# A change to a kernel

A Trainium2 kernel in raw Bass for eight cores. Each change is traced through the code before it is run; then its result is given, and at the end why.

## The inputs

From the reference program:

~~~python
kernel_name = 'mk_seq_postln_d1_jaxref_1024_8173a2'
def setup_inputs(seed: int = 0):
    np.random.seed(seed)
    _w = jnp.asarray
    def _L0_attn_setup():
        import jax, jax.numpy as jnp
        import numpy as np
        B, S, D_IN = (2, 2048, 1024)
        H, D_HEAD = (16, 64)
        key = jax.random.key(seed)
        k1, k2, k3 = jax.random.split(key, 3)
        x = jax.random.normal(k1, (B, S, D_IN), dtype=jnp.float32)
        kernel = jax.random.normal(k2, (3, H, D_IN, D_HEAD), dtype=jnp.float32) * np.float32(np.sqrt(2.0 / D_IN))
        WO = jax.random.normal(k3, (1, H * D_HEAD, D_IN), dtype=jnp.float32) * np.float32(np.sqrt(2.0 / (H * D_HEAD)))
        return {'x': x, 'kernel': kernel, 'WO': WO}
    _L0_attn_in = _L0_attn_setup()
    def _L0_ffn_setup():
        import jax, jax.numpy as jnp
        import numpy as np
        DIM = 1024
        def _reference_tuple_inner(x, W_r, W_k, W_v, mu_r, mu_k):
            B, T, C = x.shape
            x_prev = jnp.concatenate([jnp.zeros((B, 1, C), x.dtype), x[:, :-1, :]], axis=1)
            xr = mu_r * x + (1.0 - mu_r) * x_prev
            xk = mu_k * x + (1.0 - mu_k) * x_prev
            r = jax.nn.sigmoid(jnp.einsum('btc,dc->btd', xr, W_r))
            k = jnp.einsum('btc,dc->btd', xk, W_k)
            k_act = jnp.square(jax.nn.relu(k))
            out = r * jnp.einsum('btc,dc->btd', k_act, W_v)
            new_state = x[:, -1, :]
            return (out, new_state)
        key = jax.random.key(seed)
        ks = jax.random.split(key, 6)
        B, T, C = (8, 2048, DIM)
        x = jax.random.normal(ks[0], (B, T, C), dtype=jnp.float32)
        s = 1.0 / np.sqrt(C)
        W_r = jax.random.uniform(ks[1], (C, C), jnp.float32, -s, s)
        W_k = jax.random.uniform(ks[2], (C, C), jnp.float32, -s, s)
        W_v = jax.random.uniform(ks[3], (C, C), jnp.float32, -s, s)
        mu_r = jax.random.uniform(ks[4], (C,), jnp.float32)
        mu_k = jax.random.uniform(ks[5], (C,), jnp.float32)
        return {'x': x, 'W_r': W_r, 'W_k': W_k, 'W_v': W_v, 'mu_r': mu_r, 'mu_k': mu_k}
    _L0_ffn_in = _L0_ffn_setup()
    _d = {
        "L0_attn_x": _L0_attn_in["x"],
        "L0_attn_kernel": _L0_attn_in["kernel"],
        "L0_attn_WO": _L0_attn_in["WO"],
        "L0_ffn_W_r": _L0_ffn_in["W_r"],
        "L0_ffn_W_k": _L0_ffn_in["W_k"],
        "L0_ffn_W_v": _L0_ffn_in["W_v"],
        "L0_ffn_mu_r": _L0_ffn_in["mu_r"],
        "L0_ffn_mu_k": _L0_ffn_in["mu_k"],
    }
    _x0 = _d["L0_attn_x"]
    _d["L0_attn_x"] = jax.random.normal(jax.random.fold_in(jax.random.key(seed), 1), (16, 2048, 1024), dtype=_x0.dtype)
    del _x0
    return _d
~~~

## The kernel

This version passes the check below. Parts that the changes do not touch are left out, as marked.

~~~python
import contextlib
import numpy as np
import ml_dtypes
import concourse.bass as bass
import concourse.mybir as mybir
from concourse.bass_utils import run_bass_kernel_spmd
F32 = mybir.dt.float32
BF16 = mybir.dt.bfloat16
AF = mybir.ActivationFunctionType
ALU = mybir.AluOpType
D = 1024
S = 2048
NSEQ = 2
NCH = 8
QT = 512
NT = S // QT
NU = NSEQ * NT
NHP = 8
NKT = S // 128
NB = 64
JB = 8
NR = 6
VW = 192
YW = QT + 4
SCALE = 1.0 / 65536.0
EPS = 1e-5
WK, WV, WQ, WO, FR, FK, FV = range(7)
WEIGHT = {"K": WK, "V": WV, "Q": WQ, "WO": WO, "R": FR, "FK": FK, "FV": FV}
GROUPS = ("K", "V", "Q", "WO", "R", "FK", "FV", "ST")
SPLIT = (0, 1, 4, 5, 6, 7)
FULL = 2
def span(h):
    return (0, QT) if h == FULL else (h * 256, h * 256 + 256)
def parts_of(grp):
    kind = grp[0]
    if kind == "K":
        return [(kind, 2 * grp[2] + grp[4], grp[1])]
    if kind == "V":
        return [(kind, 2 * grp[2], grp[1]), (kind, 2 * grp[2] + 1, grp[1])]
    if kind == "ST":
        return []
    return [(kind, grp[2], grp[1], grp[3] if len(grp) > 3 else FULL)]
# ... lines 43 to 67 left out
def halves_of(grp):
    _, u, oc, h = grp
    return (FULL,) if u not in SPLIT else (0, 1) if h == FULL else (h,)
def pieces(h):
    return 8 if h == FULL else 4
def plan():
    order = []
    now = {"pe": 0.0, "act": 0.0, "dve": 0.0}
    at = {}
    part, bank_of = {}, {}
    bank, banks_used = [0.0, 0.0], [0]
    later = []
    side, chain = [], []
    def dve(ready, cost):
        now["dve"] = max(now["dve"], ready + 0.1) + cost
        return now["dve"]
    def act(ready, cost):
        now["act"] = max(now["act"], ready + 0.1) + cost
        return now["act"]
    def weight(grp):
        return 0.5 if grp[0] == "V" or len(grp) > 3 and grp[0] != "V" and grp[-1] != FULL and grp[0] != "K" else 1.0
    def quarter(s, q):
        if s == 0 and q == 0:
            out = []
            for tb in range(4):
                out += [("K", s, q, tb, 0), ("K", s, q, tb, 1)]
                if tb == 0:
                    out += [("Q", 0, 0), ("Q", 0, 1)]
                out += [("V", s, q, tb, tt) for tt in range(4)]
            return out
        return [("K", s, q, tb, i) for i in range(2) for tb in range(4)] + [
            ("V", s, q, tb, tt) for tb in range(4) for tt in range(4)]
# ... lines 100 to 117 left out
        elif kind in ("R", "FK"):
# ... lines 119 to 124 left out
        return max(at[x] for x in need)
    def out_of(tok):
        _, u, w, h, i = tok
        if w == 1 and (h != FULL or i % 2):
            p = i // 2 if h == FULL else i
            order.append(("OUT", u, h, p))
            if u < NU - 1:
                order.append(("XF", u + 1, p))
                at["XF", u + 1] = now["dve"] + 9.0
# ... lines 134 to 163 left out
    def piece(queue):
# ... lines 165 to 187 left out
        if kind == "R":
            bank[b] = act(now["pe"], 0.62 if short == 1 else 0.4)
            at[grp] = act(now["act"], 1.4 if short == 1 else 0.85)
        elif kind == "ST":
            at[grp] = bank[b] = now["pe"]
            if grp[3] == 1:
                norm(grp[1], grp[2], grp[4])
        else:
            free = 0.68 if short == 1 else 0.44
            cost = {"K": 0.0, "V": 0.0, "Q": 0.0, "WO": 0.95, "FK": 0.62, "FV": 1.55}[kind]
            if u == NU - 1:
                cost = {"FK": 0.7, "FV": 0.62}.get(kind, 0.0)
            bank[b] = dve(max(now["pe"], at["R", u, grp[2], grp[3]] if kind == "FV" else 0.0), free)
            now["dve"] += cost * (1.0 if short == 1 or kind == "V" else 0.65)
            at[grp] = now["dve"]
            if u == NU - 1 and kind in ("WO", "FV") and grp[2] % 2:
                order.append(("SQ", u, 0 if kind == "WO" else 1, grp[2] - 1, grp[3]))
                at[grp] = act(now["dve"], 1.3)
        if grp == ("Q", NT - 1, 7):
            order.append(("X", 1, NT - 1))
            at["X", 1, NT - 1] = now["pe"] + 13
        flush()
    def begun(queue):
        return bool(queue) and (0 < part.get(queue[0], 0) or queue[0][0] == "ST" and queue[0][3] == 1)
    def there(queue):
        if not queue:
            return False
        r = ready(queue[0])
        return r is not None and r <= now["pe"]
    def until(goal):
        while goal not in at:
            if any(tok == goal and all(x in at for x in need) for tok, need, _ in later):
                flush(goal)
                continue
            for queue in (chain, side):
                if begun(queue):
                    break
            else:
                queue = side if goal in side else chain
                if not queue or ready(queue[0]) is None:
                    flush(next(tok for tok, need, _ in later if all(x in at for x in need)))
                    continue
            piece(queue)
    waiting = []
    def product():
        u, b = waiting.pop(0)
        hp, j = divmod(b, JB)
        if j == 0:
            now["pe"] = max(now["pe"], at.get("pv", 0.0))
        now["pe"] = max(now["pe"], at["exp", u, b]) + 0.98
        order.append(("P", u, b))
        at["P", u, b] = now["pe"]
        if j == JB - 1:
            if hp:
                until(("NM", u, hp - 1))
            elif u:
                until(("NM", u - 1, 7))
            order.append(("N", u, hp))
            at["pv"] = dve(now["pe"], 1.4)
            at["rec", u, hp] = act(at["pv"], 1.85)
            need = [("rec", u, hp)]
            if u:
                need.append(("WO", u - 1, 7, 1 if u - 1 in SPLIT else FULL))
            later.append((("NM", u, hp), need, 1.4))
    order += [("init",)]
    for p in range(4):
        order.append(("XF", 0, p))
    at["XF", 0] = 0.0
    side += quarter(0, 0) + [("Q", 0, oc) for oc in (2, 3)]
    for q in (1, 2, 3):
        side += quarter(0, q)
        if q < 3:
            side += [("Q", 0, oc) for oc in (2 * q + 2, 2 * q + 3)]
    for u in range(NU):
        s, t = divmod(u, NT)
        nq = [("Q", u + 1, oc) for oc in range(8)] if u < NU - 1 else []
        if u == 3:
            for x in range(NT - 1):
                order.append(("X", 1, x))
                at["X", 1, x] = now["pe"] + 12 * (x + 1)
            side += quarter(1, 0) + nq[0:2] + quarter(1, 1) + nq[2:]
        elif u == 4:
# ... lines 270 to 272 left out
        for b in range(NB):
            hp, j = divmod(b, JB)
            if j == 0:
                until(("Q", u, hp))
# ... lines 277 to 282 left out
            done = 0.0
            end = at["exp", waiting[0][0], waiting[0][1]] if waiting else now["pe"]
            while True:
                flush()
# ... lines 287 to 291 left out
                elif there(chain):
                    queue = chain
                elif there(side) and (done < pace or early):
                    queue = side
                else:
                    break
                if not early and (done >= quota or queue is side and done >= max(pace, 1.0)):
                    break
                done += weight(queue[0])
# ... lines 301 to 307 left out
            if waiting:
                product()
            waiting.append((u, b))
            if b == 0 and u:
                chain += chain_of(u - 1)
# ... lines 313 to 321 left out
def ordinals(order):
    seen, n = {}, {}
    for tok in order:
        seen[tok[0]] = seen.get(tok[0], 0) + 1
        n[tok] = seen[tok[0]]
    return n
def banks(order):
    place, before, had = {}, {}, [None, None]
    turn = 0
    for tok in order:
# ... lines 332 to 340 left out
def weight_loads(order):
    first, last, end = {}, {}, {}
    for i, tok in enumerate(order):
# ... lines 344 to 349 left out
    for key, (begin, grp) in first.items():
# ... lines 351 to 355 left out
        for key, slot in zip(keys, slots):
            old = holds[slot]
            assert old is None or end[old] < begin
            holds[slot] = key
            loads[key] = (slot, old, last[old] if old else None, key[:2] not in seen, grp)
            seen.add(key[:2])
    return loads
def build_nc():
    nc = bass.Bass("TRN2", target_bir_lowering=False, dynamic_dma_scratch_size=8192)
    xT = nc.dram_tensor("xT", [NSEQ, D, S], F32, kind="ExternalInput")
    wts = nc.dram_tensor("wts", [7, 8, 128, 1024], F32, kind="ExternalInput")
    mus = nc.dram_tensor("mus", [128, 18], F32, kind="ExternalInput")
    outT = nc.dram_tensor("outT", [NSEQ, D, S], F32, kind="ExternalOutput")
    wsc = nc.dram_tensor("wsc", [7, 8, 128, 1024], BF16, kind="Internal")
    order = plan()
    n = ordinals(order)
    place, before = banks(order)
# ... lines 373 to 375 left out
    for key, (slot, old, after, fresh, grp) in loads.items():
        room.setdefault(after, []).append(key)
        begins.setdefault(grp, []).append(key)
        from_input[key] = (from_input[old] if old else 0) + fresh
        from_copy[key] = (from_copy[old] if old else 0) + (not fresh)
    with contextlib.ExitStack() as ctx:
        sbt = lambda name, shape, dt: ctx.enter_context(nc.sbuf_tensor(name, shape, dt))
        pst = lambda name, shape: ctx.enter_context(nc.psum_tensor(name, shape, F32))
        sem = lambda name: ctx.enter_context(nc.semaphore(name))
        KTB = sbt("ktb", [128, NHP * S], BF16)
        VTB = sbt("vtb", [128, NKT * NHP * VW], BF16)
        XTB = sbt("xtb", [128, NT * NCH * QT], BF16)
        WR = sbt("wr", [128, NR * 1024], BF16)
        QTB = sbt("qtb", [128, NCH * QT], BF16)
        PB = sbt("pb", [128, 2 * 2048], BF16)
        ABA = sbt("aba", [128, NCH * QT], BF16)
        XKA = sbt("xka", [128, NCH * QT], BF16)
        XRA = sbt("xra", [128, NCH * QT], BF16)
        RG = sbt("rg", [128, NCH * QT], BF16)
        Y1 = sbt("y1", [128, NCH * YW], F32)
        SA = [sbt("sa0", [128, QT], F32), sbt("sa1", [128, QT], F32)]
        SB = [sbt("sb0", [128, QT], F32), sbt("sb1", [128, QT], F32)]
        TA = [sbt("ta0", [128, QT], F32), sbt("ta1", [128, QT], F32)]
        TB = [sbt("tb0", [128, QT], F32), sbt("tb1", [128, QT], F32)]
        DN = sbt("dn", [128, QT], F32)
        SF = sbt("sf", [128, QT], F32)
        REST = sbt("rest", [128, 16], F32)
        SG = sbt("sg", [128, QT], F32)
        LNM = sbt("lnm", [128, QT], F32)
        RST = sbt("rst", [128, QT], F32)
        ONES = sbt("ones", [128, 128], BF16)
        MUS = sbt("musb", [128, 18], F32)
        SQ = [pst("psa", [128, 1024]), pst("psb", [128, 1024])]
        PVA = pst("pspva", [128, 512])
        PVB = pst("pspvb", [128, 512])
        BANK = [pst("psg0", [128, 512]), pst("psg1", [128, 512])]
        mus_in = sem("mus_in")
        x_in = [sem(f"x_in{t}") for t in range(NT)]
        xf_in = [sem(f"xf_in{p}") for p in range(4)]
        y_out = [sem(f"y_out{p}") for p in range(4)]
        wts_in = [sem(f"wts_in{i}") for i in range(NR)]
        wsc_in = [sem(f"wsc_in{i}") for i in range(NR)]
        wsc_out = [sem(f"wsc_out{i}") for i in range(NR)]
        mm_done = {kind: sem(f"{kind}_mm") for kind in GROUPS}
        S_mm, P_mm = sem("S_mm"), sem("P_mm")
        exp_done, R_ev, R_done = sem("exp_done"), sem("R_ev"), sem("R_done")
        rec_done, rstd_done, a_step = sem("rec_done"), sem("rstd_done"), sem("a_step")
        sq_done, scaled_done = sem("sq_done"), sem("scaled_done")
        const_set = sem("const_set")
        K_ev, V_ev, Q_ev, WO_ev = sem("K_ev"), sem("V_ev"), sem("Q_ev"), sem("WO_ev")
        FK_ev, kact_done, FV_ev = sem("FK_ev"), sem("kact_done"), sem("FV_ev")
        mean_ev, var_ev = sem("mean_ev"), sem("var_ev")
        pva_ev, pvb_ev, norm_done = sem("pva_ev"), sem("pvb_ev"), sem("norm_done")
        ysq_done, y2sq_done, apply_done = sem("ysq_done"), sem("y2sq_done"), sem("apply_done")
        mix_done, y2_done, v_step = sem("mix_done"), sem("y2_done"), sem("v_step")
        def ch(buf, k, c0=0, c1=QT):
            return buf[:, k * QT + c0:k * QT + c1]
        def y1c(j, c0=0, c1=QT, shift=0):
            return Y1[:, j * YW + 4 + c0 - shift:j * YW + 4 + c1 - shift]
        def ch2(buf, k, c0, c1):
            return bass.AP(buf, k * QT + c0, [[NCH * QT, 128], [QT, 2], [1, c1 - c0]])
        def y1c2(j, c0, c1, shift=0):
            return bass.AP(Y1, j * YW + 4 + c0 - shift, [[NCH * YW, 128], [YW, 2], [1, c1 - c0]])
        def twice(buf, c0, c1):
            return bass.AP(buf, c0, [[QT, 128], [0, 2], [1, c1 - c0]])
        def both(buf, w):
            return bass.AP(buf, 0, [[QT, 128], [w, 2], [1, w]])
        def k_act(u, oc, c0=0, c1=QT):
            return ch(XTB if u in SPLIT else XRA, oc, c0, c1)
        def freed(tok):
            kind = tok[0]
            if kind == "ST":
                return (mean_ev if tok[3] == 0 else var_ev), n["LN", tok[1], tok[2], tok[4]]
            ev = {"K": K_ev, "V": V_ev, "Q": Q_ev, "WO": WO_ev, "R": R_ev, "FK": FK_ev, "FV": FV_ev}
            return ev[kind], n[tok]
        with nc.Block() as block:
            @block.tensor
            def _(pe):
                def mm(out, lhsT, rhs, start, stop, tp=None):
                    return pe.matmul(out, lhsT, rhs, start=start, stop=stop, tile_position=tp,
                                     skip_group_check=True)
                for tok in order:
                    kind = tok[0]
                    if kind == "mm":
                        _, grp, k0, k1 = tok
                        kind = grp[0]
# ... lines 462 to 473 left out
                        wb = [loads[key][0] * 1024 for key in parts_of(grp)]
                        if kind == "K" or kind == "V":
                            _, s, q, tb, i = grp
                            if k0 == 0:
# ... lines 478 to 502 left out
                        else:
# ... lines 504 to 506 left out
                            if k0 == 0:
                                if kind == "Q":
                                    pe.wait_ge(x_in[u % NT], 16 * (u // NT + 1))
                                elif kind == "WO" and oc == 0:
                                    pe.wait_ge(norm_done, n["NM", u, NHP - 1])
                                elif kind in ("R", "FK") and oc == 0:
                                    for x in halves_of(grp):
# ... lines 514 to 516 left out
                            for k in range(k0, k1):
                                if kind == "Q":
                                    src = XTB[:, ((u % NT) * NCH + k) * QT:((u % NT) * NCH + k + 1) * QT]
                                elif kind == "FV":
                                    src = k_act(u, k, c0, c1)
                                else:
                                    src = ch({"WO": ABA, "R": XRA, "FK": XKA}[kind], k, c0, c1)
                                last = mm(out[:, 0:c1 - c0], WR[:, wb[0] + k * 128:wb[0] + (k + 1) * 128], src,
                                          k == 0, k == 7)
                        if k1 == 8:
                            last.then_inc(mm_done[kind], 1)
                    elif kind == "S":
                        _, u, b = tok
                        s, t = divmod(u, NT)
                        hp, j = divmod(b, JB)
                        if j == 0:
                            pe.wait_ge(Q_ev, n["Q", u, hp])
                        if t == 0 and j % 2 == 0:
                            pe.wait_ge(K_ev, n["K", s, hp // 2, j // 2, hp % 2])
                        for e in range(2):
                            if n[tok] > 1:
                                pe.wait_ge(exp_done, 2 * (n[tok] - 2) + e + 1)
                            c = hp * S + (2 * j + e) * 128
                            mm(SQ[e][:, 0:512], KTB[0:64, c:c + 128],
                               QTB[0:64, hp * QT:(hp + 1) * QT], True, True, tp=(0, 0))
                            mm(SQ[e][:, 512:1024], KTB[64:128, c:c + 128],
                               QTB[64:128, hp * QT:(hp + 1) * QT], True, True, tp=(64, 0)).then_inc(S_mm, 1)
                    elif kind == "P":
                        _, u, b = tok
                        s, t = divmod(u, NT)
                        hp, j = divmod(b, JB)
                        g = n["S", u, b]
                        if u == 0 and b == 0:
                            pe.wait_ge(const_set, 1)
                        pe.wait_ge(exp_done, 2 * g)
                        if j % 2 == 0 and t == 0:
                            pe.wait_ge(V_ev, n["V", s, hp // 2, j // 2, 3])
                        pb = ((g - 1) % 2) * 2048
                        heads = n["N", u, hp] - 1
                        for half, pv in ((0, PVA), (1, PVB)):
                            if j == 0 and heads:
                                pe.wait_ge(pvb_ev if half else pva_ev, heads)
                            for e in range(2):
                                kt = 2 * j + e
                                c = (kt * NHP + hp) * VW + 64 * half
                                last = mm(pv[:, :], VTB[:, c:c + 128],
                                          PB[:, pb + 1024 * e + 512 * half:pb + 1024 * e + 512 * half + 512],
                                          kt == 0, kt == NKT - 1)
                        last.then_inc(P_mm, 1)
            @block.scalar
            def _(act):
                step = 0
                act.wait_ge(mus_in, 16)
                for tok in order:
                    kind = tok[0]
                    if kind == "S":
                        g = n[tok]
                        pb = ((g - 1) % 2) * 2048
                        if g > 2:
                            act.wait_ge(P_mm, g - 2)
                        for e in range(2):
                            act.wait_ge(S_mm, 2 * (g - 1) + e + 1)
                            act.activation(PB[:, pb + 1024 * e:pb + 1024 * (e + 1)], SQ[e][:, :], AF.Exp,
                                           scale=SCALE).then_inc(exp_done, 1)
                    elif kind == "N":
                        i = n[tok] % 2
                        if n[tok] > 1:
                            act.wait_ge(norm_done, n[tok] - 1)
                        act.wait_ge(pva_ev, n[tok])
                        act.activation(DN[0:64, :], TA[i][64:128, :], AF.Ln)
                        act.wait_ge(pvb_ev, n[tok])
                        act.activation(DN[64:128, :], TB[i][0:64, :], AF.Ln).then_inc(a_step, 1)
                        step += 1
                        act.wait_ge(a_step, step)
                        act.activation(DN[:, :], DN[:, :], AF.Exp, scale=-1.0).then_inc(rec_done, 1)
                    elif kind == "LN":
                        _, u, w, h = tok
                        c0, c1 = span(h)
                        act.wait_ge(var_ev, n[tok])
                        act.activation(RST[:, c0:c1], RST[:, c0:c1], AF.Ln, bias=MUS[:, 16:17]).then_inc(a_step, 1)
                        step += 1
                        act.wait_ge(a_step, step)
                        act.activation(RST[:, c0:c1], RST[:, c0:c1], AF.Exp, scale=-0.5).then_inc(rstd_done, 1)
                    elif kind == "R":
                        _, u, oc, h = tok
                        act.wait_ge(mm_done["R"], n[tok])
                        if n[tok] > 1:
                            act.wait_ge(R_done, n[tok] - 1)
                        c0, c1 = span(h)
                        w = c1 - c0
                        act.activation(SG[:, 0:w], BANK[place[tok]][:, 0:w], AF.Exp, scale=-1.0).then_inc(R_ev, 1)
                        act.wait_ge(R_ev, n[tok])
                        act.activation(SG[:, 0:w], SG[:, 0:w], AF.Ln, bias=MUS[:, 17:18]).then_inc(a_step, 1)
                        step += 1
                        act.wait_ge(a_step, step)
                        act.activation(ch(RG, oc, c0, c1), SG[:, 0:w], AF.Exp, scale=-1.0).then_inc(R_done, 1)
                    elif kind == "SQ":
                        _, u, w, oc, h = tok
# ... lines 615 to 617 left out
                        else:
                            act.wait_ge(y2_done, n["FV", u, oc + 1, h])
                        act.activation(ch2(RG, oc, c0, c1), y1c2(oc, c0, c1), AF.Copy).then_inc(a_step, 1)
                        step += 1
                        act.wait_ge(a_step, step)
                        act.activation(ch2(XKA, oc, c0, c1), ch2(RG, oc, c0, c1), AF.Square).then_inc(sq_done, 1)
                    elif kind == "MX" and tok[1] == NU - 1:
                        _, u, to, h, i = tok
                        c0, c1 = span(h)
                        act.wait_ge(apply_done, n["AP", u, 0, h, i])
                        act.wait_ge(mix_done, n[tok] - 2)
                        for e in range(2):
                            j = 2 * i + e
                            col = j + (8 if to == "FK" else 0)
                            inst = act.activation(SB[n[tok] % 2][:, e * 256:e * 256 + 256], y1c(j, c0, c1), AF.Copy,
                                                  scale=MUS[:, col:col + 1])
                        inst.then_inc(scaled_done, 1)
            @block.vector
            def _(dve):
                steps = [0]
                def own(inst):
                    steps[0] += 1
                    inst.then_inc(v_step, 1)
                    return steps[0]
                def settle(at=None):
                    dve.wait_ge(v_step, steps[0] if at is None else at)
                last_mix = {tok[1]: tok for tok in order if tok[0] == "MX"}
                own(dve.memset(Y1[:, 0:4], 0.0))
                own(dve.memset(ONES[:, :], 1.0 / 1024.0))
                own(dve.memset(bass.AP(VTB, 64, [[NKT * NHP * VW, 128], [VW, NKT * NHP], [1, 64]]), 1.0))
                settle()
                dve.engine_nop().then_inc(const_set, 1)
                dve.wait_ge(mus_in, 16)
                own(dve.tensor_scalar(REST[:, :], MUS[:, 0:16], -1.0, 1.0, ALU.mult, ALU.add))
                settle()
                def squares(oc, h, done):
                    c0, c1 = span(h)
                    if h == FULL:
                        rg, xka, y = ch(RG, oc), ch(XKA, oc), y1c(oc)
                    else:
                        rg, xka, y = ch2(RG, oc - 1, c0, c1), ch2(XKA, oc - 1, c0, c1), y1c2(oc - 1, c0, c1)
                    own(dve.tensor_copy(rg, y))
                    settle()
                    dve.tensor_tensor(xka, rg, rg, ALU.mult).then_inc(done, 1 if h == FULL else 2)
                for tok in order:
                    kind = tok[0]
                    if kind == "K":
# ... lines 665 to 667 left out
                        if s:
                            dve.wait_ge(S_mm, 2 * n["S", NT - 1, hp * JB + JB - 1])
                        dve.tensor_copy(KTB[:, hp * S + tb * QT: hp * S + (tb + 1) * QT],
                                        BANK[place[tok]][:, :]).then_inc(K_ev, 1)
                    elif kind == "V":
                        _, s, q, tb, tt = tok
                        dve.wait_ge(mm_done["V"], n[tok])
                        if s:
                            dve.wait_ge(P_mm, n["P", NT - 1, (2 * q + 1) * JB + JB - 1])
                        elif tok == ("V", 0, 0, 0, 0):
                            dve.wait_ge(const_set, 1)
                        c = ((tb * 4 + tt) * NHP + 2 * q) * VW
                        src = BANK[place[tok]]
                        dve.tensor_copy(
                            bass.AP(VTB, c, [[NKT * NHP * VW, 128], [VW, 2], [128, 2], [1, 64]]),
                            src[:, 0:256].rearrange("p (a b c) -> p a b c", a=2, b=2)).then_inc(V_ev, 1)
                    elif kind == "Q":
                        _, u, oc = tok
                        dve.wait_ge(mm_done["Q"], n[tok])
                        if u:
                            dve.wait_ge(S_mm, 2 * n["S", u - 1, oc * JB + JB - 1])
                        dve.tensor_copy(ch(QTB, oc), BANK[place[tok]][:, :]).then_inc(Q_ev, 1)
                    elif kind == "N":
                        _, u, hp = tok
                        i = n[tok] % 2
                        dve.wait_ge(P_mm, n["P", u, hp * JB + JB - 1])
                        dve.tensor_copy(TA[i][:, :], PVA[:, :]).then_inc(pva_ev, 1)
                        dve.tensor_copy(TB[i][:, :], PVB[:, :]).then_inc(pvb_ev, 1)
                    elif kind == "NM":
                        _, u, hp = tok
                        i = n["N", u, hp] % 2
                        dve.wait_ge(rec_done, n["N", u, hp])
                        if u:
                            dve.wait_ge(mm_done["WO"], n["WO", u - 1, 7, 1 if u - 1 in SPLIT else FULL])
                        dve.tensor_tensor(ABA[0:64, hp * QT:(hp + 1) * QT], TA[i][0:64, :], DN[0:64, :], ALU.mult)
                        dve.tensor_tensor(ABA[64:128, hp * QT:(hp + 1) * QT], TB[i][64:128, :], DN[64:128, :],
                                          ALU.mult).then_inc(norm_done, 1)
                    elif kind == "WO":
                        _, u, oc, h = tok
                        c0, c1 = span(h)
                        dve.wait_ge(mm_done["WO"], n[tok])
                        if oc % 2 == 0 and h != 1:
                            dve.wait_ge(xf_in[oc // 2], 16 * (u + 1))
                        dve.tensor_tensor(y1c(oc, c0, c1), BANK[place[tok]][:, 0:c1 - c0], y1c(oc, c0, c1),
                                          ALU.add).then_inc(WO_ev, 1)
                        if u < NU - 1 and (oc % 2 or h == FULL):
                            dve.wait_ge(WO_ev, n[tok])
                            squares(oc, h, ysq_done)
                    elif kind == "LN":
# ... lines 717 to 722 left out
                        dve.wait_ge(mean_ev, n[tok])
                        own(dve.tensor_tensor(RST[:, c0:c1], LNM[:, c0:c1], LNM[:, c0:c1], ALU.mult))
                        settle()
                        dve.scalar_tensor_tensor(RST[:, c0:c1], RST[:, c0:c1], -1.0,
                                                 BANK[sq][:, o0:o0 + c1 - c0], ALU.mult, ALU.add).then_inc(var_ev, 1)
                    elif kind == "AP":
                        _, u, w, h, i = tok
                        c0, c1 = span(h)
                        if i == 0:
                            dve.wait_ge(rstd_done, n["LN", u, w, h])
                        if n[tok] > 2:
                            dve.wait_ge(apply_done, n[tok] - 2)
# ... lines 735 to 737 left out
                        else:
                            sa, y = both(sa, 256), y1c2(2 * i, c0, c1)
                            mean, rstd = twice(LNM, c0, c1), twice(RST, c0, c1)
                        own(dve.tensor_tensor(sa, y, mean, ALU.subtract))
                        settle()
                        dve.tensor_tensor(y, sa, rstd, ALU.mult).then_inc(apply_done, 1)
                    elif kind == "MX":
                        _, u, to, h, i = tok
                        c0, c1 = span(h)
                        out, col = (XRA, 0) if to == "R" else (XKA, 8)
                        if i == 0 and h != 1 and u % NT == 0 and to == ("FK" if u in SPLIT else "R"):
                            own(dve.memset(bass.AP(Y1, 3, [[NCH * YW, 128], [YW, 8], [1, 1]]), 0.0))
                            settle()
                        sb = SB[n[tok] % 2]
                        if u < NU - 1:
                            dve.wait_ge(apply_done, n["AP", u, 0, h, i])
                            if n[tok] > 2:
                                dve.wait_ge(mix_done, n[tok] - 2)
# ... lines 756 to 773 left out
                        if tok == last_mix.get(u):
                            own(inst)
                            settle()
                            inst = dve.tensor_copy(
                                bass.AP(Y1, 3, [[NCH * YW, 128], [YW, 8], [1, 1]]),
                                bass.AP(Y1, QT + 3, [[NCH * YW, 128], [YW, 8], [1, 1]]))
                        inst.then_inc(mix_done, 1)
                    elif kind == "FK":
                        _, u, oc, h = tok
                        c0, c1 = span(h)
                        src = BANK[place[tok]][:, 0:c1 - c0]
                        dve.wait_ge(mm_done["FK"], n[tok])
                        tmp = SF[:, 0:c1 - c0]
                        if n[tok] > 1:
                            dve.wait_ge(kact_done, n[tok] - 1)
                        if oc == 0:
                            dve.wait_ge(mix_done, n["MX", u, "FK", h, pieces(h) - 1])
                        dve.tensor_single_scalar(tmp, src, 0.0, ALU.max).then_inc(FK_ev, 1)
                        dve.wait_ge(FK_ev, n[tok])
                        dve.tensor_tensor(k_act(u, oc, c0, c1), tmp, tmp, ALU.mult).then_inc(kact_done, 1)
                    elif kind == "FV":
                        _, u, oc, h = tok
# ... lines 796 to 804 left out
                        dve.tensor_tensor(SF[:, 0:w], ch(RG, oc, c0, c1), BANK[place[tok]][:, 0:w],
                                          ALU.mult).then_inc(FV_ev, 1)
                        dve.wait_ge(FV_ev, n[tok])
                        dve.tensor_tensor(y1c(oc, c0, c1), SF[:, 0:w], y1c(oc, c0, c1), ALU.add).then_inc(y2_done, 1)
                        if u < NU - 1 and (oc % 2 or h == FULL):
                            dve.wait_ge(y2_done, n[tok])
                            squares(oc, h, y2sq_done)
            @block.sync
            def _(sp):
                def load(key):
                    slot, old, after, fresh, _ = loads[key]
                    sp.wait_ge(mm_done[old[0]], n[after])
                    if loads[old][3]:
                        sp.wait_ge(wsc_out[slot], 16 * from_input[old])
                    sp.dma_start(WR[:, slot * 1024:(slot + 1) * 1024],
                                 wsc[WEIGHT[key[0]], key[1], :, :]).then_inc(wsc_in[slot], 16)
                def keep(key):
                    slot = loads[key][0]
                    sp.wait_ge(wts_in[slot], 16 * from_input[key])
                    sp.dma_start(wsc[WEIGHT[key[0]], key[1], :, :],
                                 WR[:, slot * 1024:(slot + 1) * 1024]).then_inc(wsc_out[slot], 16)
                    stored[key[:2]] = (slot, 16 * from_input[key])
                stored = {}
                sp.dma_start(MUS[:, :], mus[:, :]).then_inc(mus_in, 16)
                for tok in order:
                    if tok[0] == "mm" and tok[2] == 0:
                        for key in begins.get(tok[1], []):
                            if loads[key][3]:
                                keep(key)
                    for key in room.get(tok, []):
                        if not loads[key][3]:
                            slot, value = stored[key[:2]]
                            sp.wait_ge(wsc_out[slot], value)
                            load(key)
            @block.gpsimd
            def _(pool):
                def x_tile(s, t):
                    return bass.AP(xT, s * D * S + t * QT, [[S, 128], [128 * S, 8], [1, QT]])
                def load_x(s, t):
                    if s:
                        pool.wait_ge(mm_done["K"], n["K", 0, 3, t, 1])
                        pool.wait_ge(mm_done["V"], n["V", 0, 3, t, 3])
                        pool.wait_ge(mm_done["Q"], n["Q", t, 7])
                        if t == 0:
                            pool.wait_ge(mm_done["FV"], n["FV", 1, 7, FULL])
                    pool.dma_start(bass.AP(XTB, t * NCH * QT, [[NT * NCH * QT, 128], [QT, 8], [1, QT]]),
                                   x_tile(s, t)).then_inc(x_in[t], 16)
                def load_w(key):
                    slot, old, after, fresh, _ = loads[key]
                    if old is not None:
                        pool.wait_ge(mm_done[old[0]], n[after])
                        if loads[old][3]:
                            pool.wait_ge(wsc_out[slot], 16 * from_input[old])
                    pool.dma_start(WR[:, slot * 1024:(slot + 1) * 1024],
                                   wts[WEIGHT[key[0]], key[1], :, :]).then_inc(wts_in[slot], 16)
                first = room[None]
                load_w(first[0])
                load_x(0, 0)
                for key in first[1:]:
                    load_w(key)
                for t in range(1, NT):
                    load_x(0, t)
                for tok in order:
                    kind = tok[0]
                    if kind == "X":
                        load_x(tok[1], tok[2])
                    elif kind == "XF":
                        _, u, p = tok
                        s, t = divmod(u, NT)
                        if u:
                            pool.wait_ge(y_out[p], 16 * u)
                        pool.dma_start(bass.AP(Y1, 2 * p * YW + 4, [[NCH * YW, 128], [YW, 2], [1, QT]]),
                                       bass.AP(xT, s * D * S + 2 * p * 128 * S + t * QT,
                                               [[S, 128], [128 * S, 2], [1, QT]])).then_inc(xf_in[p], 16)
                    elif kind == "OUT":
                        _, u, h, p = tok
                        s, t = divmod(u, NT)
                        c0, c1 = span(h)
                        pool.wait_ge(apply_done, n["AP", u, 1, h, 2 * p + 1 if h == FULL else p])
                        pool.dma_start(
                            bass.AP(outT, s * D * S + 2 * p * 128 * S + t * QT + c0, [[S, 128], [128 * S, 2], [1, c1 - c0]]),
                            y1c2(2 * p, c0, c1)).then_inc(y_out[p], 16)
                    for key in room.get(tok, []):
                        if loads[key][3]:
                            load_w(key)
                for p in range(4):
                    pool.wait_ge(y_out[p], 16 * (NU + 1))
    return nc
_NC_CACHE = [None]
def kernel(L0_attn_x, L0_attn_kernel, L0_attn_WO, L0_ffn_W_r, L0_ffn_W_k,
# ... lines 895 to 903 left out
    B = x.shape[0]
    ncore = 8
    def by_chunk(w):
        return np.ascontiguousarray(w.reshape(8, 128, 8, 128).transpose(2, 1, 0, 3)).reshape(8, 128, D)
# ... lines 908 to 933 left out
~~~

## The check

Each version is built for the chip and then run in the instruction-level simulator with its race detector on. The run must end, and the outputs must be finite and agree with the reference within bounds. A version can fail by a data race, a semaphore race, a deadlock, NaN or inf, wrong values, a read of memory that it has not written, or a refusal by the build. The simulator fills memory that was never written with NaN and refuses most reads of bytes that still belong to an earlier tile.

## Change 1, to the kernel above

~~~diff
--- before.py
+++ after.py
@@ -20,7 +20,7 @@
 NB = 64
 JB = 8
 NR = 6
-VW = 192
+VW = 128
 YW = QT + 4
 SCALE = 1.0 / 65536.0
 EPS = 1e-5
@@ -234,7 +234,7 @@
         hp, j = divmod(b, JB)
         if j == 0:
             now["pe"] = max(now["pe"], at.get("pv", 0.0))
-        now["pe"] = max(now["pe"], at["exp", u, b]) + 0.98
+        now["pe"] = max(now["pe"], at["exp", u, b]) + 0.85
         order.append(("P", u, b))
         at["P", u, b] = now["pe"]
         if j == JB - 1:
@@ -243,12 +243,12 @@
             elif u:
                 until(("NM", u - 1, 7))
             order.append(("N", u, hp))
-            at["pv"] = dve(now["pe"], 1.4)
-            at["rec", u, hp] = act(at["pv"], 1.85)
+            at["pv"] = dve(now["pe"], 0.7)
+            at["rec", u, hp] = act(now["pe"], 1.0) + 3.0
             need = [("rec", u, hp)]
             if u:
                 need.append(("WO", u - 1, 7, 1 if u - 1 in SPLIT else FULL))
-            later.append((("NM", u, hp), need, 1.4))
+            later.append((("NM", u, hp), need, 0.7))
     order += [("init",)]
     for p in range(4):
         order.append(("XF", 0, p))
@@ -396,18 +396,20 @@
         SA = [sbt("sa0", [128, QT], F32), sbt("sa1", [128, QT], F32)]
         SB = [sbt("sb0", [128, QT], F32), sbt("sb1", [128, QT], F32)]
         TA = [sbt("ta0", [128, QT], F32), sbt("ta1", [128, QT], F32)]
-        TB = [sbt("tb0", [128, QT], F32), sbt("tb1", [128, QT], F32)]
-        DN = sbt("dn", [128, QT], F32)
+        DN = [sbt("dn0", [128, QT], F32), sbt("dn1", [128, QT], F32)]
+        LD = sbt("ld", [128, 256], F32)
+        RC = [sbt("rc0", [128, 256], F32), sbt("rc1", [128, 256], F32)]
         SF = sbt("sf", [128, QT], F32)
         REST = sbt("rest", [128, 16], F32)
         SG = sbt("sg", [128, QT], F32)
         LNM = sbt("lnm", [128, QT], F32)
         RST = sbt("rst", [128, QT], F32)
         ONES = sbt("ones", [128, 128], BF16)
+        ONE = sbt("one", [128, 32], BF16)
         MUS = sbt("musb", [128, 18], F32)
         SQ = [pst("psa", [128, 1024]), pst("psb", [128, 1024])]
-        PVA = pst("pspva", [128, 512])
-        PVB = pst("pspvb", [128, 512])
+        PV = pst("pspv", [128, 512])
+        DS = pst("psds", [128, 512])
         BANK = [pst("psg0", [128, 512]), pst("psg1", [128, 512])]
         mus_in = sem("mus_in")
         x_in = [sem(f"x_in{t}") for t in range(NT)]
@@ -416,16 +418,17 @@
         wts_in = [sem(f"wts_in{i}") for i in range(NR)]
         wsc_in = [sem(f"wsc_in{i}") for i in range(NR)]
         wsc_out = [sem(f"wsc_out{i}") for i in range(NR)]
+        dn_in = [sem("dn_in0"), sem("dn_in1")]
         mm_done = {kind: sem(f"{kind}_mm") for kind in GROUPS}
         S_mm, P_mm = sem("S_mm"), sem("P_mm")
         exp_done, R_ev, R_done = sem("exp_done"), sem("R_ev"), sem("R_done")
-        rec_done, rstd_done, a_step = sem("rec_done"), sem("rstd_done"), sem("a_step")
+        ds_ev, rec_done, rstd_done, a_step = sem("ds_ev"), sem("rec_done"), sem("rstd_done"), sem("a_step")
         sq_done, scaled_done = sem("sq_done"), sem("scaled_done")
         const_set = sem("const_set")
         K_ev, V_ev, Q_ev, WO_ev = sem("K_ev"), sem("V_ev"), sem("Q_ev"), sem("WO_ev")
         FK_ev, kact_done, FV_ev = sem("FK_ev"), sem("kact_done"), sem("FV_ev")
         mean_ev, var_ev = sem("mean_ev"), sem("var_ev")
-        pva_ev, pvb_ev, norm_done = sem("pva_ev"), sem("pvb_ev"), sem("norm_done")
+        pv_ev, norm_done = sem("pv_ev"), sem("norm_done")
         ysq_done, y2sq_done, apply_done = sem("ysq_done"), sem("y2sq_done"), sem("apply_done")
         mix_done, y2_done, v_step = sem("mix_done"), sem("y2_done"), sem("v_step")
         def ch(buf, k, c0=0, c1=QT):
@@ -553,15 +556,23 @@
                             pe.wait_ge(V_ev, n["V", s, hp // 2, j // 2, 3])
                         pb = ((g - 1) % 2) * 2048
                         heads = n["N", u, hp] - 1
-                        for half, pv in ((0, PVA), (1, PVB)):
-                            if j == 0 and heads:
-                                pe.wait_ge(pvb_ev if half else pva_ev, heads)
-                            for e in range(2):
-                                kt = 2 * j + e
-                                c = (kt * NHP + hp) * VW + 64 * half
-                                last = mm(pv[:, :], VTB[:, c:c + 128],
-                                          PB[:, pb + 1024 * e + 512 * half:pb + 1024 * e + 512 * half + 512],
-                                          kt == 0, kt == NKT - 1)
+                        if j == 0 and heads:
+                            pe.wait_ge(pv_ev, heads)
+                        for e in range(2):
+                            kt = 2 * j + e
+                            for c in range(4):
+                                v = (kt * NHP + hp) * VW + 32 * c
+                                w = pb + 1024 * e + 512 * (c // 2)
+                                mm(PV[32 * c:32 * c + 32, :], VTB[:, v:v + 32], PB[:, w:w + 512],
+                                   kt == 0, kt == NKT - 1, tp=(0, 32 * c))
+                        if j == 0 and heads:
+                            pe.wait_ge(ds_ev, heads)
+                        for e in range(2):
+                            kt = 2 * j + e
+                            for c in range(4):
+                                w = pb + 1024 * e + 256 * c
+                                last = mm(DS[32 * c:32 * c + 32, 0:256], ONE[:, :], PB[:, w:w + 256],
+                                          kt == 0, kt == NKT - 1, tp=(0, 32 * c))
                         last.then_inc(P_mm, 1)
             @block.scalar
             def _(act):
@@ -579,16 +590,14 @@
                             act.activation(PB[:, pb + 1024 * e:pb + 1024 * (e + 1)], SQ[e][:, :], AF.Exp,
                                            scale=SCALE).then_inc(exp_done, 1)
                     elif kind == "N":
-                        i = n[tok] % 2
+                        act.wait_ge(P_mm, n["P", tok[1], tok[2] * JB + JB - 1])
                         if n[tok] > 1:
-                            act.wait_ge(norm_done, n[tok] - 1)
-                        act.wait_ge(pva_ev, n[tok])
-                        act.activation(DN[0:64, :], TA[i][64:128, :], AF.Ln)
-                        act.wait_ge(pvb_ev, n[tok])
-                        act.activation(DN[64:128, :], TB[i][0:64, :], AF.Ln).then_inc(a_step, 1)
-                        step += 1
-                        act.wait_ge(a_step, step)
-                        act.activation(DN[:, :], DN[:, :], AF.Exp, scale=-1.0).then_inc(rec_done, 1)
+                            act.wait_ge(rec_done, n[tok] - 1)
+                        act.activation(LD[:, :], DS[:, 0:256], AF.Ln).then_inc(ds_ev, 1)
+                        if n[tok] > 2:
+                            act.wait_ge(dn_in[n[tok] % 2], 8 * 16 * ((n[tok] - 1) // 2))
+                        act.wait_ge(ds_ev, n[tok])
+                        act.activation(RC[n[tok] % 2][:, :], LD[:, :], AF.Exp, scale=-1.0).then_inc(rec_done, 1)
                     elif kind == "LN":
                         _, u, w, h = tok
                         c0, c1 = span(h)
@@ -644,7 +653,7 @@
                 last_mix = {tok[1]: tok for tok in order if tok[0] == "MX"}
                 own(dve.memset(Y1[:, 0:4], 0.0))
                 own(dve.memset(ONES[:, :], 1.0 / 1024.0))
-                own(dve.memset(bass.AP(VTB, 64, [[NKT * NHP * VW, 128], [VW, NKT * NHP], [1, 64]]), 1.0))
+                own(dve.memset(ONE[:, :], 1.0))
                 settle()
                 dve.engine_nop().then_inc(const_set, 1)
                 dve.wait_ge(mus_in, 16)
@@ -678,9 +687,7 @@
                             dve.wait_ge(const_set, 1)
                         c = ((tb * 4 + tt) * NHP + 2 * q) * VW
                         src = BANK[place[tok]]
-                        dve.tensor_copy(
-                            bass.AP(VTB, c, [[NKT * NHP * VW, 128], [VW, 2], [128, 2], [1, 64]]),
-                            src[:, 0:256].rearrange("p (a b c) -> p a b c", a=2, b=2)).then_inc(V_ev, 1)
+                        dve.tensor_copy(VTB[:, c:c + 256], src[:, 0:256]).then_inc(V_ev, 1)
                     elif kind == "Q":
                         _, u, oc = tok
                         dve.wait_ge(mm_done["Q"], n[tok])
@@ -691,16 +698,17 @@
                         _, u, hp = tok
                         i = n[tok] % 2
                         dve.wait_ge(P_mm, n["P", u, hp * JB + JB - 1])
-                        dve.tensor_copy(TA[i][:, :], PVA[:, :]).then_inc(pva_ev, 1)
-                        dve.tensor_copy(TB[i][:, :], PVB[:, :]).then_inc(pvb_ev, 1)
+                        if n[tok] > 2:
+                            dve.wait_ge(norm_done, n[tok] - 2)
+                        dve.tensor_copy(TA[i][:, :], PV[:, :]).then_inc(pv_ev, 1)
                     elif kind == "NM":
                         _, u, hp = tok
-                        i = n["N", u, hp] % 2
-                        dve.wait_ge(rec_done, n["N", u, hp])
+                        g = n["N", u, hp]
+                        dve.wait_ge(dn_in[g % 2], 8 * 16 * ((g + 1) // 2))
+                        dve.wait_ge(pv_ev, g)
                         if u:
                             dve.wait_ge(mm_done["WO"], n["WO", u - 1, 7, 1 if u - 1 in SPLIT else FULL])
-                        dve.tensor_tensor(ABA[0:64, hp * QT:(hp + 1) * QT], TA[i][0:64, :], DN[0:64, :], ALU.mult)
-                        dve.tensor_tensor(ABA[64:128, hp * QT:(hp + 1) * QT], TB[i][64:128, :], DN[64:128, :],
+                        dve.tensor_tensor(ABA[:, hp * QT:(hp + 1) * QT], TA[g % 2][:, :], DN[g % 2][:, :],
                                           ALU.mult).then_inc(norm_done, 1)
                     elif kind == "WO":
                         _, u, oc, h = tok
@@ -824,9 +832,23 @@
                     sp.dma_start(wsc[WEIGHT[key[0]], key[1], :, :],
                                  WR[:, slot * 1024:(slot + 1) * 1024]).then_inc(wsc_out[slot], 16)
                     stored[key[:2]] = (slot, 16 * from_input[key])
-                stored = {}
+                def spread(u, hp):
+                    g = n["N", u, hp]
+                    sp.wait_ge(rec_done, g)
+                    if g > 2:
+                        sp.wait_ge(norm_done, g - 2)
+                    for c in range(4):
+                        for r in range(2):
+                            p0, w = 64 * (c // 2) + 32 * r, 256 * (c % 2)
+                            sp.dma_start(DN[g % 2][p0:p0 + 32, w:w + 256],
+                                         RC[g % 2][32 * c:32 * c + 32, :]).then_inc(dn_in[g % 2], 16)
+                stored, held = {}, []
                 sp.dma_start(MUS[:, :], mus[:, :]).then_inc(mus_in, 16)
                 for tok in order:
+                    if tok[0] == "N":
+                        held.append((tok[1], tok[2]))
+                    elif held and (tok[0] == "S" or tok == ("NM",) + held[0]):
+                        spread(*held.pop(0))
                     if tok[0] == "mm" and tok[2] == 0:
                         for key in begins.get(tok[1], []):
                             if loads[key][3]:
~~~

### Trace

1. Hunks in order.
- `VW` 192 → 128: the stride of VTB per (key tile, head pair).
- Planner: costs for `P`, `pv`, `rec` and `NM` change, so `order` may shift.
- Buffers: TB goes, DN becomes a pair, and LD, RC[2] and ONE are new. PSUM: PVA/PVB become PV/DS.
- Semaphores: `dn_in[2]`, `ds_ev` and `pv_ev` replace `pva_ev`/`pvb_ev`.
- PE `P`: four 32-column PV tiles and four DS tiles per key tile.
- ACT `N`: Ln of DS into LD, Exp into RC.
- DVE: the memset is now ONE, the V copy is contiguous, `N` copies PV, `NM` is one multiply.
- SP: `spread` issues eight DMAs RC → DN per head pair.

2. Space. VTB loses 16·8·64·2 = 16384 bytes per partition. TB frees 4096. DN adds 2048, LD 1024, RC 2048 and ONE 64. SBUF shrinks. PSUM is 4 (SQ) + PV + DS + 2 = 8 banks, as before.

3. Does the V layout match its readers? `V` copies 256 columns to `((tb*4+tt)*NHP + 2*q)*128`. The old rearrange read them as (pair, head, 64), so the pair stride is now 128 and head 1 sits at +64. PE reads `v = (kt*NHP+hp)*VW + 32*c`: c = 0,1 is head 0 and c = 2,3 is head 1. Its moving operand is `512*(c // 2)`, head 0's or head 1's exponentials. For kt=15, hp=7, c=3 the end is 127·128+128 = 16384, the width of VTB. PV rows 0–63 hold head 0 and 64–127 head 1, the rows that ABA took before. The layout is consistent.

4. Are the column tiles legal? `lhsT` is [128,32], the output is `PV[32*c:32*c+32]`, `tp=(0, 32*c)`. The Trainium skill on TensorE has the column position follow the output's start partition, at 0/32/64/96, and allows it. Each `kt == 0` start clears one bank over the quadrants written, as the skill's PSUM page states, so the four interleaved groups in PV do not clear each other. All four use row tile 0, so the row-tile collision does not arise. DS repeats this over columns 0:256.

5. Denominators. DS tile c sums `PB[pb + 1024*e + 256*c]`: c=0 is head 0, queries 0–255; c=1 head 0, 256–511; c=2,3 head 1. All 32 rows of a tile hold the same sums because ONE is all 1.0. ONE is memset before `settle()` and `const_set`, and PE waits `const_set` at the first P. The accumulation covers kt 0 to 15, giving the full sum over 2048 keys.

6. Does `spread` put them in the right place? c=0: DN partitions 0–31 and 32–63, columns 0–255. c=1: the same partitions, columns 256–511. c=2,3: partitions 64–127. All of DN[128,512] is written by eight DMAs, so nothing unwritten is read. The multiply PV × DN is then row-for-row correct.

7. `dn_in` counts. Each use adds 8·16 = 128. `NM` waits `128*((g+1)//2)`: g=1 → 128 on slot 1; g=2 → 128 on slot 0; g=3 → 256 on slot 1; g=64 → 4096 on slot 0, its 32nd use. ACT waits `128*((n-1)//2)` for n>2: n=3 → 128, n=4 → 128, n=64 → 31·128. Can increments of use g+2 satisfy a wait meant for g? `spread(g+2)` waits `norm_done >= g`, reached only after NM g passed its full count, and `rec_done >= g+2`, reached only after ACT's wait. Every wait asks for a complete total while one use is in flight on that semaphore.

8. Buffer reuse.
- PV: PE at j=0 waits `pv_ev >= heads`, after the TA copy.
- DS: PE waits `ds_ev >= heads`, after the Ln. That wait stands before the first DS matmul.
- ACT and DVE both wait for the last P of the head. `P_mm` hangs on the last DS matmul, and matmuls complete in program order, so PV is complete too. ACT reads DS and DVE reads PV, different banks.
- LD: Ln n waits `rec_done >= n-1`; Exp waits `ds_ev >= n`.
- RC: Exp n overwrites use n−2 after `dn_in` shows those DMAs landed.
- TA: the copy waits `norm_done >= n-2`; `until(("NM", u, hp - 1))` places that NM earlier on DVE's own queue.
- DN: `spread` waits `norm_done >= g-2`.

9. Removed waits. ACT's `norm_done` wait guarded the single DN; DN is now guarded on SP. ACT's `pva_ev`/`pvb_ev` waits covered reads of TA/TB, which ACT no longer makes. NM's `rec_done` wait is replaced by `dn_in`, reached only through `rec_done`. ABA's wait on `mm_done["WO"]` stays. The memset of VTB's ones columns goes along with its readers.

10. Can SP block the machine? `held` receives N, and `spread` is issued at the next S, or at that head's own NM if that comes first. For the final head no S follows, and the NM branch issues it. `spread` waits for ACT's N g and DVE's NM g−2, both earlier in `order`. The printed SP `load` waits for `mm_done` of the token at which it stands, and `keep` for an input load that POOL issues at an earlier token. Thus SP waits only backward in `order`. NM on DVE needs SP to reach no later than that NM token. PE's needs at j=0, `pv_ev` and `ds_ev`, come from the preceding N and do not depend on SP. No cycle appears.

11. Planner. `P`, `N` and `NM` tokens keep their names; costs change, and `rec` now starts from `now["pe"]` instead of `at["pv"]`. `NM` still needs `rec`, and `until` forces each NM before the next N. The bodies of `ready`, `flush`, `chain_of` and `weight_loads` are partly left out; the assertion `old is None or end[old] < begin` for a moved order cannot be settled from the printed lines. Semaphores rise by two. Hidden uses of TB or the old DN cannot be checked; the printed former users are all rewritten.

12. Weighing. No fault was found in printed lines. The riskiest new access is the spread into DN by eight DMAs on a shared semaphore; `sp.wait_ge(norm_done, g - 2)` with NM's full-count wait closes it. What remains is the shifted plan against unseen allocation code. The forecast is a pass.

Verdict before the run: it passes the check (chance of passing: 77 in 100).

### Result

The version passed the check. It also gave the right result on a Trainium2 chip.

## Why change 1 passed

A near version failed with a data race:

~~~text
PsumBankConflict: PSUM bank conflict (core 0): PE WRITE(psds) and the earlier Activation READ(psds) both use PSUM bank 5, partitions 0-31, and nothing orders them: the earlier instruction is Activation instruction #19 and engine PE is only synchronized with Activation instructions through #18.
Prior Instruction I-19062 : ACT Activation out=[dt.float32@ld_set:[[256, 128], [1, 256]]] in=[dt.float32@psds_set:[[512, 128], [1, 256]], 0, 1, 0] func=ActivationFunctionType.Ln  update:S[ds_ev]++1
[cut]
~~~

From that version to this one:

~~~diff
--- before.py
+++ after.py
@@ -559,6 +559,4 @@
                         if j == 0 and heads:
                             pe.wait_ge(pv_ev, heads)
-                            if heads > 1:
-                                pe.wait_ge(ds_ev, heads - 1)
                         for e in range(2):
                             kt = 2 * j + e
@@ -568,10 +566,11 @@
                                 mm(PV[32 * c:32 * c + 32, :], VTB[:, v:v + 32], PB[:, w:w + 512],
                                    kt == 0, kt == NKT - 1, tp=(0, 32 * c))
-                        d0 = 256 * (heads % 2)
+                        if j == 0 and heads:
+                            pe.wait_ge(ds_ev, heads)
                         for e in range(2):
                             kt = 2 * j + e
                             for c in range(4):
                                 w = pb + 1024 * e + 256 * c
-                                last = mm(DS[32 * c:32 * c + 32, d0:d0 + 256], ONE[:, :], PB[:, w:w + 256],
+                                last = mm(DS[32 * c:32 * c + 32, 0:256], ONE[:, :], PB[:, w:w + 256],
                                           kt == 0, kt == NKT - 1, tp=(0, 32 * c))
                         last.then_inc(P_mm, 1)
@@ -592,9 +591,8 @@
                                            scale=SCALE).then_inc(exp_done, 1)
                     elif kind == "N":
-                        d0 = 256 * ((n[tok] - 1) % 2)
                         act.wait_ge(P_mm, n["P", tok[1], tok[2] * JB + JB - 1])
                         if n[tok] > 1:
                             act.wait_ge(rec_done, n[tok] - 1)
-                        act.activation(LD[:, :], DS[:, d0:d0 + 256], AF.Ln).then_inc(ds_ev, 1)
+                        act.activation(LD[:, :], DS[:, 0:256], AF.Ln).then_inc(ds_ev, 1)
                         if n[tok] > 2:
                             act.wait_ge(dn_in[n[tok] % 2], 8 * 16 * ((n[tok] - 1) // 2))
~~~

The change holds. It could most easily have broken at the DS bank. Each head ends with ACT's `act.activation(LD[:, :], DS[:, 0:256], AF.Ln)`, and PE soon starts the next head's sums in that bank. The line that keeps them apart is `pe.wait_ge(ds_ev, heads)` at `j == 0`, before the first DS matmul: `ds_ev` is raised by the Ln itself.

The near version alternated halves with `d0 = 256 * (heads % 2)` and waited only for `ds_ev, heads - 1`, and only if `heads > 1`. So head 2 (`heads` = 1) had no DS wait. Its first P waits `exp_done` 18, the ninth S block's second Exp; Ln of head 1 is likely the next ACT instruction. That fits the message: Activation #19 against PE synchronized through #18, both on bank 5, partitions 0-31. The columns differ, 256-511 written against 0-255 read.

The deciding rule comes from the Trainium skill's PSUM page and from the message: two engines on one bank and quadrant collide even at disjoint columns, so halves of one bank are no double buffer. This version passed in the simulator and, separately, gave the right result on the chip.

The trace in hindsight. The forecast was right. Step 8 decided it: PE's `ds_ev >= heads` stands before the first DS matmul. It names DS reuse and the right line, though step 12 ranks the spread into DN as riskier.

Step 10 is false at "do not depend on SP". `ds_ev` for head 4 follows `rec_done` 3, and Exp 3 waits `dn_in` 128, which SP's DMAs raise. `pv_ev` for head 3 follows `norm_done` 1, whose NM also waits `dn_in`. The freedom from a cycle rests instead on SP waiting only backward in `order`, which that step also states.

The counts in steps 2, 3, 7 and 11 hold on recounting. Step 11 left the shifted plan to unprinted lines; the pass settles that for this order.

To carry over. When a PSUM accumulator read by another engine is reused for the next group in the same bank and quadrant, and that read is not itself held back until after the new group's matmuls, check that the writer waits for the read of the immediately preceding group; splitting the bank by columns does not relax that wait.
